# Attention with experts, then gated local-latent attention and two rotary transformer layers

A Trainium2 kernel in raw Bass, and a series of changes to it. Each change is traced through the code, then its result is given.

Each iteration merges up to three instruction streams per engine: a first attention layer with experts, the head of the next row, and a second part with windowed attention, latent attention and two rotary layers. `merge` interleaves the streams by the numbers they yield, and `paced` maps the first part's slots onto the second part's. Queries and keys are cut into three bfloat16 parts, spilled to DRAM scratch and loaded back as 72-row stacks plus two rows for the row maximum. `Banks` rotates matmul products over three PSUM banks and turns a plan into counts: `full` waits until a product is filled, `brought` gives the count at which an engine has emptied it, and `take` waits for the product three places earlier. Semaphores order everything else, and one `area` buffer is reused by stacks, parts and layer buffers.

## The inputs

The reference program's inputs, by name, type and shape:

~~~text
L0_attn_x: float32 [16, 512, 128]
L0_attn_w_att_val: float32 [16, 8, 8]
L0_attn_wv_w: float32 [128, 128]
L0_attn_wv_b: float32 [128]
L0_attn_out_w: float32 [128, 128]
L0_attn_out_b: float32 [128]
L0_ffn_W1: float32 [8, 128, 512]
L0_ffn_W2: float32 [8, 512, 128]
L0_ffn_Wg: float32 [128, 8]
L0_ffn_bg: float32 [8]
L1_attn_wq: float32 [128, 128]
L1_attn_wk: float32 [128, 128]
L1_attn_wv: float32 [128, 128]
L1_attn_wgq: float32 [128, 64]
L1_attn_wgk: float32 [128, 64]
L1_attn_wgv: float32 [128, 64]
L1_attn_r_out_w: float32 [64, 128]
L1_attn_gate_local_w: float32 [16, 8]
L1_attn_gate_remote_w: float32 [16, 8]
L1_attn_w_out: float32 [128, 128]
L1_ffn_wqkv: float32 [2, 128, 1536]
L1_ffn_q_scale: float32 [2, 64]
L1_ffn_k_scale: float32 [2, 64]
L1_ffn_wo: float32 [2, 512, 128]
L1_ffn_ln_g: float32 [2, 128]
L1_ffn_ln_b: float32 [2, 128]
L1_ffn_w1: float32 [2, 128, 682]
L1_ffn_b1: float32 [2, 682]
L1_ffn_w2: float32 [2, 341, 128]
L1_ffn_b2: float32 [2, 128]
~~~

## The kernel

This version passes the check below. Parts that the changes do not touch are left out, as marked.

~~~python
from contextlib import ExitStack
import numpy as np
import concourse.bass as bass
from concourse import mybir
ALU = mybir.AluOpType
ACT = mybir.ActivationFunctionType
AX = mybir.AxisListType
F32 = mybir.dt.float32
BF16 = mybir.dt.bfloat16
I32 = mybir.dt.int32
P = 128
B, T, E = 16, 512, 128
NT = T // P
H0, D0 = 16, 8
NX, HX = 8, 512
XC = HX // P
WIN = 32
LH, NL = 8, 64
POOL = T // NL
FH, FD, FW = 8, 64, 64
INNER = FH * FD
HID = int(E * 4 * 2 / 3)
HC = [(c, min(P, HID - c)) for c in range(0, HID, P)]
DEPTH = 2
UNITS = FH // 2 * NT
SPLIT = 3
STACK = SPLIT * SPLIT * D0
ROWS = STACK + 2
G = H0 // 4
LKEYS = P + WIN
FKEYS = P + FW
EPS = 1e-5
MASKED = -1e30
A_FIRST, A_MAX, A_PROJ, A_END, A_NEXT = 0, 13, 139, 173, 176
A_GROUP = (15, 37, 60, 84)
A_EXPERT = (110, 117, 124, 131, 144, 151, 158, 165)
EARLY = 4
A_KNOTS = (0, 15, 37, 60, 84, 108, 124, 140, 156, 172, 200)
PACE = (1, 10, 30, 50, 70, 88, 110, 140, 170, 200, 250)
B_AT = 9
LAYER = 110
LAYER_AT = B_AT + 79
UNIT = 1.8
QKV = 7
HEAD_SCALE = float(D0) ** -0.5
QK_SCALE = 8.0
RSQRT_MAGIC = float(0x5F3759DF)
# ... lines 48 to 81 left out
class Banks:
    def __init__(self, tiles, filled, emptied, plan):
        self.tiles, self.filled, self.emptied = tiles, filled, emptied
        self.number, self.outs = {}, {}
        count = dict.fromkeys(emptied, 0)
        self.plan = [product for product, _ in plan]
        for n, (product, engines) in enumerate(plan):
            assert product not in self.number, product
            self.number[product] = n
            for e in engines:
                count[e] += 1
            self.outs[product] = {e: (emptied[e], count[e]) for e in engines}
    def bank(self, product):
        return self.tiles[self.number[product] % len(self.tiles)]
    def made(self, product):
        return self.filled, self.number[product] + 1
    def brought(self, product, engine):
        return self.outs[product][engine]
    def take(self, pe, product):
        n = self.number[product] - len(self.tiles)
        for semaphore, value in self.outs[self.plan[n]].values() if n >= 0 else ():
            pe.wait_ge(semaphore, value)
        return self.bank(product)
    def full(self, eng, product):
        eng.wait_ge(*self.made(product))
        return self.bank(product)
def paced(stream):
    for slot in stream:
        yield float(np.interp(slot, A_KNOTS, PACE))
def merge(*streams):
    heads = [next(s, None) for s in streams]
    while any(h is not None for h in heads):
        n = min((h, i) for i, h in enumerate(heads) if h is not None)[1]
        heads[n] = next(streams[n], None)
def mixer_kernel(nc, x_in, att_w, wv0T, wv0_b, wo0T, wo0_b, W1, W2, Wg, bg, wq, wk, wv, wgqk, wgv,
# ... lines 117 to 119 left out
    with ctx:
        def sb(name, shape, dt=F32):
            return ctx.enter_context(nc.sbuf_tensor(name, shape, dt))
        sems = []
        def sem(name):
            sems.append(ctx.enter_context(nc.semaphore(name)))
            return sems[-1]
        banks = [ctx.enter_context(nc.psum_tensor(f"bank{i}", [P, T], F32)) for i in range(8)]
# ... lines 128 to 148 left out
        RING = 2
# ... lines 150 to 153 left out
        PR_A = 8
# ... lines 155 to 173 left out
        PR_B = 4
# ... lines 175 to 177 left out
        loc_b, rem_b = sb("loc_b", [P, NT, E]), sb("rem_b", [P, NT, NL])
        gate_b = sb("gate_b", [P, NT, 2, H0])
        mix_b, s_b = sb("mix_b", [P, T]), sb("s_b", [P, T])
        kT = sb("kT", [P, FH // 2, 2, T])
        V_f = sb("V_f", [P, NT, FH, FD + 1])
        ss, rn = sb("ss", [P, 2, FH]), sb("rn", [P, 2, 3, 2 * FH])
        nmax_f, mhi_f = sb("nmax_f", [P, NT, FH]), sb("mhi_f", [P, NT, FH], BF16)
        mparts_f, mT_f = sb("mparts_f", [P, NT, 2, FH]), sb("mT_f", [P, T], BF16)
        rden_f = sb("rden_f", [P, 2, 2])
        AREA = RING * 4 * T + LH * (T + NL) // 2 + 3 * T
        area, used = sb("area", [P, AREA]), [0]
        def take_area(words, rows=P):
            used[0] += words
            assert used[0] <= AREA, used
            return area[0:rows, used[0] - words:used[0]]
        Kst_b, Qst_b = (take_area(RING * 4 * T // 2, ROWS).bitcast(BF16).rearrange("p (r h t) -> p r h t", r=RING, t=T)
                        for _ in range(2))
        Qst_l = take_area(LH * T // 2, ROWS).bitcast(BF16).rearrange("p (h t) -> p h t", t=T)
        Kst_l = take_area(LH * NL // 2, ROWS).bitcast(BF16).rearrange("p (h t) -> p h t", t=NL)
        assert 3 * SPLIT * T // 2 <= used[0]
        parts_b = area[:, 0:3 * SPLIT * T // 2].bitcast(BF16).rearrange("p (w c t) -> p w c t", w=3, t=T)
        qkg_b = take_area(3 * T).rearrange("p (w t) -> p w t", t=T)
        used[0] = 0
        qk_raw, sq = (take_area(4 * INNER).rearrange("p (b a n) -> p b a n", b=2, a=2) for _ in range(2))
        cosp = prob_b[:].rearrange("p r t -> p (r t)").rearrange("p (b a n) -> p b a n", b=2, a=2)
        qT = take_area(FH // 2 * T).rearrange("p (c t) -> p c t", t=T)
        used[0] = 0
        oT_f = take_area(INNER // P * T).rearrange("p (c t) -> p c t", t=T)
        gelu_f, u_f = take_area(T), take_area(len(HC) * T).rearrange("p (c t) -> p c t", t=T)
        otok_f = sb("otok_f", [P, 2, NT, P])
        qk_rot = otok_f[:].rearrange("p c t d -> p (c t d)").rearrange("p (a n) -> p a n", a=2)
        def scratch(name, shape):
            return nc.dram_tensor(name, shape, BF16, kind="Internal").ap()
        dq_a, dk_a, dm_a = scratch("dq_a", [H0, SPLIT, D0, SPLIT, T]), scratch("dk_a", [H0, SPLIT, D0, SPLIT, T]), scratch("dm_a", [G, 8, T])
        dq_b, dk_b, dm_b = scratch("dq_b", [H0, SPLIT, D0, SPLIT, T]), scratch("dk_b", [H0, SPLIT, D0, SPLIT, T]), scratch("dm_b", [G, 8, T])
        dq_l, dk_l, dm_l = scratch("dq_l", [LH, SPLIT, D0, SPLIT, T]), scratch("dk_l", [LH, SPLIT, D0, SPLIT, NL]), scratch("dm_l", [16, T])
        acc_a, acc_b = banks[3], banks[7]
        s_weights, s_setup, s_zeroed = sem("weights"), sem("setup"), sem("zeroed")
        rotary = prob_a[:, 0:2, :].rearrange("p a t -> p (a t)").rearrange("p (a t d) -> p a t d", a=4, d=FD)
        with nc.Block() as block:
            @block.sync
            def _(sp):
                loads = [(ident[:], consts["ident"]), (ident_bf[:], consts["ident_bf"]),
                         (win_q[:], consts["win_q"]), (win_k[:], consts["win_k"]),
                         (band_q[:], consts["band_q"]), (band_k[:], consts["band_k"]),
                         (lat_q[:], consts["lat_q"].rearrange("p (t l) -> p t l", l=NL)), (lat_k[:], consts["lat_k"]),
                         (blocks[:], consts["blocks"]), (pick[:], consts["pick"].rearrange("p (h k) -> p h k", k=P)),
                         (rotary, consts["rotary"].rearrange("p (a t d) -> p a t d", a=4, d=FD)),
                         (att_c[:], att_w.rearrange("h d e -> (h d) e")), (wv0_s[:], wv0T), (wo0_s[:], wo0T),
                         (bv0[:], wv0_b.partition_broadcast(P)), (bo0[:], wo0_b.partition_broadcast(P)),
                         (Wg_s[:], Wg), (bg_s[:], bg.partition_broadcast(P)),
# ... lines 229 to 273 left out
                        for lo in (0, FD // 2):
                            hi = FD // 2 - lo
                            nc.vector.tensor_tensor(
                                rotf[:, l, 2 * a + 1, :, lo:lo + 32], rotary[:, 2 * a + 1, :, lo:lo + 32],
                                s[:, :, hi:hi + 32].to_broadcast([P, NT, 32]), ALU.mult)
        def engine_sems(p):
            return {e: sem(f"{p}_emptied_by_{e}") for e in ("act", "dve")}
        a_x_in, a_xn, a_split, a_spill = (sem(n) for n in ("a_x_in", "a_xn", "a_split", "a_spill"))
        a_stack = [sem(f"a_stack{g}") for g in range(G)]
        a_mparts, a_mspill, a_mrow = sem("a_mparts"), [sem(f"a_mspill{g}") for g in range(G)], [sem(f"a_mrow{g}") for g in range(G)]
        a_av, a_og, a_tanh, a_x1 = (sem(n) for n in ("a_av", "a_og", "a_tanh", "a_x1"))
        a_w = [sem("a_expert0"), sem("a_expert1")]
        a_filled, a_emptied = sem("a_filled"), engine_sems("a")
        h_filled, h_emptied = sem("h_filled"), engine_sems("h")
        a_dve_step = sem("a_dve_step")
        b_x, b_xn, b_pool, b_split, b_spill = (sem(n) for n in ("b_x", "b_xn", "b_pool", "b_split", "b_spill"))
        b_ones, b_lstack = sem("b_ones"), sem("b_lstack")
        b_stack = [sem(f"b_stack{g}") for g in range(G)]
        b_mparts, b_mspill, b_mrow = sem("b_mparts"), [sem(f"b_mspill{g}") for g in range(G)], [sem(f"b_mrow{g}") for g in range(G)]
        b_lmparts, b_lmspill, b_lmrow = sem("b_lmparts"), sem("b_lmspill"), sem("b_lmrow")
        b_av, b_og, b_gate, b_mix = (sem(n) for n in ("b_av", "b_og", "b_gate", "b_mix"))
        b_filled, b_emptied = sem("b_filled"), engine_sems("b")
        b_dve_step, b_pool_step = sem("b_dve_step"), sem("b_pool_step")
        f_sq, f_cos, f_turned, f_rot, f_mparts = (sem(n) for n in ("f_sq", "f_cos", "f_turned", "f_rot", "f_mparts"))
        f_x, f_norm, f_gelu = (sem(n) for n in ("f_x", "f_norm", "f_gelu"))
        b_tanh, b_out, b_stored = sem("b_tanh"), sem("b_out"), sem("b_stored")
        first = [[("first", g, j, t) for j in range(4) for t in range(NT)] for g in range(G)]
        second = [[("second", g, k, j) for k in range(NT) for j in range(4)] for g in range(G)]
        plan_head = [("xnT", ["act"]), ("xw", ["act"]), ("v", ["dve"]), ("logits", ["dve"])]
        plan_a = [(f, ["dve"]) for f in first[0]] + [(("mT", 0), ["act"])]
        def plan_experts(e0, e1):
            return sum(([(("hid", e, c), ["act"]) for c in range(XC)] + [(("y", e), ["dve"])] for e in range(e0, e1)), [])
# ... lines 306 to 352 left out
        BA = Banks(banks[0:3], a_filled, a_emptied, plan_a)
        BH = Banks(banks[0:3], h_filled, h_emptied, plan_head)
        BB = Banks(banks[4:7], b_filled, b_emptied, plan_b)
        def transposes(dst, src, n=E, inc=None):
            for t in range(NT):
                last = nc.tensor.transpose(dst[0:n, t * P:(t + 1) * P], src[:, t, :], ident[:])
            last.then_inc(inc, 1)
        def chain(eng, s):
            count = [0]
            def link(ins):
                count[0] += 1
                ins.then_inc(s, 1)
                eng.wait_ge(s, count[0])
            return link
        def rsqrt(link, v, y, t):
            link(nc.vector.tensor_scalar(y.bitcast(I32), v.bitcast(I32), 1, None, ALU.logical_shift_right))
            link(nc.vector.tensor_scalar(y.bitcast(I32), y.bitcast(I32), -1.0, RSQRT_MAGIC, ALU.mult, ALU.add))
            for _ in range(3):
                link(nc.vector.scalar_tensor_tensor(out=t, in0=v, scalar=-0.5, in1=y, op0=ALU.mult, op1=ALU.mult))
                link(nc.vector.tensor_tensor(t, t, y, ALU.mult))
                link(nc.vector.scalar_tensor_tensor(out=y, in0=t, scalar=1.5, in1=y, op0=ALU.add, op1=ALU.mult))
        def layernorm(link, src, dst, stats, mv, rs, inc):
# ... lines 375 to 379 left out
            link(last)
            link(nc.vector.tensor_scalar(rs[:, 0, :], mv[:, :, 1], EPS, None, ALU.add))
            rsqrt(link, rs[:, 0, :], rs[:, 1, :], rs[:, 2, :])
            for t in range(NT):
                last = nc.vector.tensor_scalar(dst[:, t, :], src[:, t, :], mv[:, t, 0:1], rs[:, 1, t:t + 1],
                                               ALU.subtract, ALU.mult)
            last.then_inc(inc, 1)
        def split(link, src, res, parts, inc):
            link(nc.vector.tensor_copy(parts[0], src))
            link(nc.vector.tensor_tensor(res, src, parts[0], ALU.subtract))
            link(nc.vector.tensor_copy(parts[1], res))
            link(nc.vector.tensor_tensor(res, res, parts[1], ALU.subtract))
            nc.vector.tensor_copy(parts[2], res).then_inc(inc, 1)
        def split_max(link, nmax, mhi, parts, inc):
            link(nc.vector.tensor_copy(mhi, nmax))
            nc.vector.tensor_copy(parts[0], mhi)
            nc.vector.tensor_tensor(parts[1], nmax, mhi, ALU.subtract).then_inc(inc, 1)
        def spill(sp, parts_q, parts_k, dq, dk, s):
            for i in range(SPLIT):
                sp.dma_start(dq[:, i, :, 0:SPLIT - i, :], parts_q[:, i:SPLIT, :]).then_inc(s, 16)
                if i:
                    sp.dma_start(dq[:, i, :, SPLIT - i:SPLIT, :], parts_q[:, 0:i, :]).then_inc(s, 16)
                sp.dma_start(dk[:, i], parts_k).then_inc(s, 16)
        SPILLED, STACKED = 8 * 16, 2 * 16
        def load_stack(sp, dq, dk, h, n, Qst, Kst, s):
            for stack, d in ((Qst, dq), (Kst, dk)):
                sp.dma_start(stack[0:STACK], d[h:h + n].rearrange("h i d c t -> (i d c) h t")).then_inc(s, 16)
        def max_to_stack(sp, mT, dm, Qst, spilled, landed):
            sp.dma_start(dm, mT).then_inc(spilled, 16)
            sp.wait_ge(spilled, 16)
            sp.dma_start(Qst[STACK:ROWS, :, :], dm.rearrange("(a h) t -> a h t", a=2)).then_inc(landed, 16)
        def a_stack_load(sp, g):
            load_stack(sp, dq_a, dk_a, 4 * g, 4, Qst_a[:, g % RING], Kst_a[:, g % RING], a_stack[g])
        def head_sync(sp, b, after_body):
            yield A_NEXT
            if after_body:
                sp.wait_ge(a_x1, 1)
            sp.dma_start(x_a[:], x_in[b, :, :].rearrange("o (n p) f -> p (o n) f", p=P)).then_inc(a_x_in, 16)
            yield A_NEXT + 12
            sp.wait_ge(a_split, 1)
            spill(sp, parts_a[:, 1], parts_a[:, 0], dq_a, dk_a, a_spill)
            sp.wait_ge(a_spill, SPILLED)
            for g in range(RING):
                a_stack_load(sp, g)
            for g in range(RING):
                sp.wait_ge(a_stack[g], STACKED)
        def a_sync(sp):
            def experts(e0, e1):
                for e in range(e0, e1):
                    yield A_EXPERT[e] - 9
                    if e >= 2:
                        sp.wait_ge(*BA.made(("y", e - 2)))
                    sp.dma_start(W1_s[:, e % 2, :], W1[e]).then_inc(a_w[e % 2], 16)
                    sp.dma_start(W2_s[:, e % 2], W2[e].rearrange("(c p) d -> p c d", p=P)).then_inc(a_w[e % 2], 16)
# ... lines 434 to 459 left out
        def a_tensor(pe):
            def first_pass(g, n):
                _, _, j, t = f = first[g][n]
                if n == 0 and g >= RING:
                    pe.wait_ge(a_stack[g], STACKED)
                nc.tensor.matmul(BA.take(pe, f)[:], Qst_a[0:STACK, g % RING, j, t * P:(t + 1) * P],
                                 Kst_a[0:STACK, g % RING, j, :], start=True, stop=True).then_inc(a_filled, 1)
            def max_rows(g):
                pe.wait_ge(a_mparts, g + 1)
                transposes(BA.take(pe, ("mT", g)), mparts_a[:, g].rearrange("p t a j -> p t (a j)"), 8, a_filled)
            def values(g, k):
                pe.wait_ge(*BA.brought(("second", g, k, 3), "act"))
                if k == 0:
                    if g:
                        pe.wait_ge(a_og, g)
                for j in range(4):
                    last = nc.tensor.matmul(acc_a[32 * j:32 * j + D0 + 1, :], V_a[:, k, 4 * g + j, :],
                                            prob_a[:, (4 * k + j) % PR_A, :], start=(k == 0), stop=(k == NT - 1))
                last.then_inc(a_av, 1)
# ... lines 479 to 529 left out
        def head_scalar(act):
            yield A_NEXT + 3
            for n, product in enumerate(("xnT", "xw")):
                nc.scalar.activation(kq_a[:, n, :], BH.full(act, product)[:], ACT.Copy).then_inc(h_emptied["act"], 1)
                if n == 0:
                    yield A_NEXT + 5
        def a_scalar(act):
            def bring(product, dst, func=ACT.Copy, rows=P, **kw):
                nc.scalar.activation(dst, BA.full(act, product)[0:rows, :], func, **kw).then_inc(a_emptied["act"], 1)
            def experts(e0, e1):
                for e in range(e0, e1):
                    for c in range(XC):
                        yield A_EXPERT[e] + c
                        if c == 0:
                            if e:
                                act.wait_ge(*BA.made(("y", e - 1)))
                            else:
                                act.wait_ge(a_av, 4 * G)
                        bring(("hid", e, c), hid_a[:, c, :], ACT.Gelu_apprx_tanh)
# ... lines 549 to 573 left out
        def head_vector(dve, link):
# ... lines 575 to 580 left out
            nc.vector.tensor_tensor(V_a[:, :, :, 0:D0], ps[:].rearrange("p (t h d) -> p t h d", t=NT, d=D0),
                                    bv0[:].rearrange("p (h d) -> p h d", d=D0).unsqueeze(1)
                                    .to_broadcast([P, NT, H0, D0]), ALU.add).then_inc(emptied, 1)
            ps = BH.full(dve, "logits")
            nc.vector.tensor_tensor(lg_a[:], ps[:, 0:NT * NX].rearrange("p (t e) -> p t e", e=NX),
                                    bg_s[:].unsqueeze(1).to_broadcast([P, NT, NX]), ALU.add).then_inc(emptied, 1)
            dve.wait_ge(*BH.brought("logits", "dve"))
            link(nc.vector.tensor_reduce(out=mx_a[:], in_=lg_a[:], op=ALU.max, axis=AX.X))
# ... lines 589 to 597 left out
        def a_vector(dve, link, beside_b):
            emptied = a_emptied["dve"]
            def first_pass(g, n):
                _, _, j, t = f = first[g][n]
                nc.vector.tensor_reduce(out=nmax_a[:, g, t, j:j + 1], in_=BA.full(dve, f)[:], op=ALU.max, axis=AX.X,
                                        negate=True).then_inc(emptied, 1)
            def max_parts(g):
                dve.wait_ge(*BA.brought(first[g][-1], "dve"))
                split_max(link, nmax_a[:, g], mhi_a[:, g], [mparts_a[:, g, :, p, :] for p in range(2)], a_mparts)
            def experts(e0, e1):
                for e in range(e0, e1):
# ... lines 609 to 612 left out
                    for t in range(NT):
# ... lines 614 to 616 left out
                        else:
                            last = nc.vector.scalar_tensor_tensor(out=y, in0=src, scalar=hot, in1=y, op0=ALU.mult, op1=ALU.add)
                    last.then_inc(emptied, 1)
            for n in range(16):
                yield A_FIRST + 0.7 * n
# ... lines 622 to 624 left out
            for g in range(G):
# ... lines 626 to 635 left out
                nc.vector.tensor_tensor(otok_a[:, :, 32 * g:32 * g + 32].rearrange("p t (j d) -> p t j d", d=D0),
                                        ps[:, :, :, 0:D0], rden_a[:].unsqueeze(3).to_broadcast([P, NT, 4, D0]),
                                        ALU.mult).then_inc(emptied, 1)
            yield from experts(0, EARLY)
            yield A_PROJ + 3
            tiles = "p (t e) -> p t e"
            ps = BA.full(dve, "proj")
            nc.vector.tensor_tensor(s_a[:].rearrange(tiles, e=E), ps[:].rearrange(tiles, e=E),
                                    bo0[:].unsqueeze(1).to_broadcast([P, NT, E]), ALU.add).then_inc(emptied, 1)
            yield from experts(EARLY, NX)
            yield A_END + 1
            dve.wait_ge(a_tanh, 1)
            link(nc.vector.scalar_tensor_tensor(out=th_a[:], in0=th_a[:], scalar=1.0, in1=y_a[:], op0=ALU.add, op1=ALU.mult))
            link(nc.vector.tensor_tensor(th_a[:], th_a[:], s_a[:], ALU.mult))
            if beside_b:
                dve.wait_ge(b_x, 1)
            nc.vector.scalar_tensor_tensor(out=x1_a[:].rearrange("p t e -> p (t e)"), in0=th_a[:], scalar=0.5,
                                           in1=x_a[:].rearrange("p t e -> p (t e)"), op0=ALU.mult, op1=ALU.add).then_inc(a_x1, 1)
        def b_sync(sp, b):
            yield 4
            sp.wait_ge(b_split, 1)
            spill(sp, parts_b[:, 0], parts_b[:, 1], dq_b, dk_b, b_spill)
            spill(sp, parts_b[0:64, 2], parts_b[64:P, 2, :, 0:NL], dq_l, dk_l, b_spill)
            sp.wait_ge(b_spill, 2 * SPILLED)
            def stack(g):
                load_stack(sp, dq_b, dk_b, 4 * g, 4, Qst_b[:, g % RING], Kst_b[:, g % RING], b_stack[g])
            stack(0)
            sp.dma_start(Kst_b[STACK:ROWS].rearrange("p r h t -> p (r h t)"), consts["ones_bf"]).then_inc(b_ones, 16)
            sp.dma_start(Kst_l[STACK:ROWS].rearrange("p h t -> p (h t)"), consts["ones_bf"][:, 0:LH * NL]).then_inc(b_ones, 16)
            load_stack(sp, dq_l, dk_l, 0, LH, Qst_l, Kst_l, b_lstack)
            stack(1)
            yield B_AT + 11
            sp.wait_ge(*BB.brought(("mT", 0), "act"))
            max_to_stack(sp, mT_b[:, 0, :], dm_b[0], Qst_b[:, 0], b_mspill[0], b_mrow[0])
            sp.wait_ge(*BB.brought("lmT", "act"))
            max_to_stack(sp, mT_l[:], dm_l, Qst_l, b_lmspill, b_lmrow)
            for g in range(G):
                if g + 1 < G:
                    yield B_AT + 23 + 12 * g
                    sp.wait_ge(*BB.made(bsecond[g][-1]))
                    if g + RING < G:
                        stack(g + RING)
                    sp.wait_ge(*BB.brought(("mT", g + 1), "act"))
                    max_to_stack(sp, mT_b[:, (g + 1) % 2, :], dm_b[g + 1], Qst_b[:, (g + 1) % RING], b_mspill[g + 1], b_mrow[g + 1])
            yield LAYER_AT + LAYER * DEPTH + 4
            sp.wait_ge(b_out, 1)
            sp.dma_start(out[b, :, :].rearrange("o (n p) f -> p (o n) f", p=P), x_f[:]).then_inc(b_stored, 16)
            sp.wait_ge(b_stored, 16)
        def b_gpsimd(pool):
            yield 0
            nc.gpsimd.tensor_copy(x_b[:], x1_a[:]).then_inc(b_x, 1)
            for l in range(DEPTH):
                for t in range(NT):
# ... lines 689 to 702 left out
                    pool.wait_ge(f_cos, n + 1)
                    nc.gpsimd.tensor_tensor(cosp[:, t % 2], cosp[:, t % 2], sq[:, t % 2], ALU.add).then_inc(f_turned, 1)
        def b_tensor(pe):
            yield 1
            pe.wait_ge(b_xn, 1)
            transposes(BB.take(pe, "xnT"), xn_b, inc=b_filled)
            yield 2
# ... lines 710 to 716 left out
            last.then_inc(b_filled, 1)
            pe.wait_ge(b_pool, 1)
            nc.tensor.matmul(BB.take(pe, "gv")[:, 0:NL], pool_b[:].rearrange("p a l -> p (a l)"), wgv_s[:],
                             start=True, stop=True).then_inc(b_filled, 1)
# ... lines 721 to 726 left out
            def first_pass(g, n):
                _, _, t, hp = f = bfirst[g][n]
                if n == 0:
                    pe.wait_ge(b_stack[g], STACKED)
                skip = WIN if t == 0 else 0
                nk = LKEYS - skip
# ... lines 733 to 740 left out
            def max_rows(g):
                pe.wait_ge(b_mparts, g + 1)
                transposes(BB.take(pe, ("mT", g)), mparts_b[:, g].rearrange("p t a j -> p t (a j)"), 8, b_filled)
# ... lines 744 to 761 left out
            for t in range(NT):
                yield B_AT + 9 + t / 4
                if t == 0:
                    pe.wait_ge(b_lstack, STACKED)
                ps = BB.take(pe, ("lfirst", t))
                nc.tensor.matmul(ps[:], ident_bf[:], lat_q[:, t, :].unsqueeze(1).to_broadcast([P, LH, NL]), start=True, stop=False)
# ... lines 768 to 774 left out
            for g in range(G):
                for n in range(8):
# ... lines 777 to 779 left out
                    if n == 0:
                        pe.wait_ge(b_mrow[g], 16)
                        pe.wait_ge(b_ones, 32)
                    _, _, k, hp = s = bsecond[g][n]
                    nq = min(LKEYS, T - k * P)
# ... lines 785 to 840 left out
                def queries_keys_T(t):
                    pe.wait_ge(f_rot, NT * l + t + 1)
                    for a in range(2):
                        ps = BB.take(pe, ("qkT", l, t, a))
                        for c in range(FH // 2):
                            last = nc.tensor.transpose(ps[:, c * P:(c + 1) * P], qk_rot[:, a, c * P:(c + 1) * P], ident[:])
                        last.then_inc(b_filled, 1)
# ... lines 848 to 951 left out
        def b_scalar(act):
            def bring(product, dst, func=ACT.Copy, rows=slice(0, P), cols=slice(0, T), last=True, **kw):
                ins = nc.scalar.activation(dst, BB.full(act, product)[rows, cols], func, **kw)
                if last:
                    ins.then_inc(b_emptied["act"], 1)
            def shifted(product):
                bring(product, hT[0:64, :], rows=slice(0, 64), last=False)
                bring(product, hT[64:P, 1:T], rows=slice(64, P), cols=slice(0, T - 1))
# ... lines 960 to 971 left out
            for a in range(2):
                half = slice(64 * a, 64 * a + 64)
                last = nc.scalar.activation(V_l[half, :, 16 * a:16 * a + D0],
                                            ps[half, 0:NL].rearrange("p (u a d) -> p u a d", a=2, d=D0)[:, :, a, :], ACT.Copy)
            last.then_inc(b_emptied["act"], 1)
            ps = BB.full(act, "gates")
            nc.scalar.activation(gate_b[:].rearrange("p t g h -> p (t g h)"), ps[:, 0:P], ACT.Tanh,
                                 scale=0.5).then_inc(b_emptied["act"], 1)
            yield B_AT + 9
            bring(("mT", 0), mT_b[:, 0, :], rows=slice(0, 8))
            yield B_AT + 11
            bring("lmT", mT_l[:], rows=slice(0, 2 * LH))
            for g in range(G):
                for n in range(8):
                    yield B_AT + 13 + 12 * g + n
                    if n % 2 == 0 and 4 * g + n // 2 >= 2:
                        act.wait_ge(b_av, 4 * g + n // 2 - 1)
                    nq = min(LKEYS, T - n // 2 * P)
                    if g == 0 and n == 0:
                        act.wait_ge(b_split, 1)
                    bring(bsecond[g][n], prob_b[:, n % PR_B, 0:2 * nq], ACT.Exp, cols=slice(0, 2 * nq), scale=HEAD_SCALE)
                yield B_AT + 21 + 12 * g
                if g + 1 < G:
                    if g >= 1:
                        act.wait_ge(b_mspill[g - 1], 16)
                    bring(("mT", g + 1), mT_b[:, (g + 1) % 2, :], rows=slice(0, 8))
                act.wait_ge(b_av, 4 * g + 4)
                if g:
                    act.wait_ge(*BB.made(("oT", g - 1)))
                nc.scalar.activation(og_b[:], acc_b[:], ACT.Copy).then_inc(b_og, 1)
            for u in range(4):
                yield B_AT + 63 + u
                bring(("lsecond", u), prob_b[:, u, :], ACT.Exp, scale=HEAD_SCALE)
            yield B_AT + 67
            act.wait_ge(b_av, 4 * G + 1)
# ... lines 1007 to 1017 left out
                def queries_keys_T(t):
                    ps = BB.full(act, ("qkT", l, t, 0))
                    nc.scalar.activation(qT[:, :, t * P:(t + 1) * P], ps[:].rearrange("p (c q) -> p c q", q=P), ACT.Copy)\
                        .then_inc(b_emptied["act"], 1)
                    ps = BB.full(act, ("qkT", l, t, 1))
                    for a in range(2):
                        half = slice(64 * a, 64 * a + 64)
                        last = nc.scalar.activation(kT[half, :, a, t * P:(t + 1) * P],
                                                    ps[half, :].rearrange("p (c q) -> p c q", q=P), ACT.Copy)
                    last.then_inc(b_emptied["act"], 1)
# ... lines 1028 to 1067 left out
            act.wait_ge(f_x, 2 * DEPTH)
            nc.scalar.activation(mix_b[:], x_f[:].rearrange("p t e -> p (t e)"), ACT.Tanh, scale=0.5).then_inc(b_tanh, 1)
        def b_vector(dve):
            link = chain(dve, b_dve_step)
            emptied = b_emptied["dve"]
            yield 0
            dve.wait_ge(b_x, 1)
            layernorm(link, x_b, xn_b, stats_b, mv_b, rs_b, b_xn)
            yield 1
            dve.wait_ge(*BB.brought("xnT", "act"))
            link(nc.vector.tensor_reduce(out=psum_l[:, 0, :], in_=xnT_b[:].rearrange("p (l t) -> p l t", t=POOL), op=ALU.add,
                                         axis=AX.X))
            for a in range(2):
                last = nc.vector.tensor_scalar(pool_b[:, a, :], psum_l[:, 0, :], 1.0 / POOL, None, ALU.mult)
            last.then_inc(b_pool, 1)
            yield 2
            ps = BB.full(dve, "gqk")
            nc.vector.tensor_reduce(out=psum_l[64:P, 1, :], in_=ps[64:P, :].rearrange("p (l t) -> p l t", t=POOL), op=ALU.add,
                                    axis=AX.X).then_inc(emptied, 1)
            dve.wait_ge(*BB.brought("gqk", "dve"))
            nc.vector.memset(qkg_b[64:P, 2, NL:T], 0.0)
            link(nc.vector.tensor_scalar(qkg_b[64:P, 2, 0:NL], psum_l[64:P, 1, :], 1.0 / POOL, None, ALU.mult))
            yield 3
            dve.wait_ge(*BB.brought("gqk", "act"))
            split(link, qkg_b[:], res_b, [parts_b[:, :, c, :] for c in range(SPLIT)], b_split)
            dve.wait_ge(*BB.brought("gates", "act"))
            g2 = gate_b[:].rearrange("p t g h -> p (t g h)")
            nc.vector.tensor_scalar(g2, g2, 0.5, 0.5, ALU.mult, ALU.add).then_inc(b_gate, 1)
            def first_pass(g, n):
                _, _, t, hp = f = bfirst[g][n]
                nk = LKEYS - (WIN if t == 0 else 0)
                nc.vector.tensor_reduce(out=nmax_b[:, g, t, 2 * hp:2 * hp + 2],
                                        in_=BB.full(dve, f)[:, 0:2 * nk].rearrange("p (a k) -> p a k", a=2),
                                        op=ALU.max, axis=AX.X, negate=True).then_inc(emptied, 1)
            def max_parts(g):
                dve.wait_ge(*BB.brought(bfirst[g][-1], "dve"))
                split_max(link, nmax_b[:, g], mhi_b[:, g], [mparts_b[:, g, :, p, :] for p in range(2)], b_mparts)
            for n in range(8):
                yield B_AT + n
                first_pass(0, n)
            yield B_AT + 8
            max_parts(0)
            for t in range(NT):
                yield B_AT + 9 + t / 4
                nc.vector.tensor_reduce(out=nmax_l[:, t, :], in_=BB.full(dve, ("lfirst", t))[:].rearrange("p (h l) -> p h l", l=NL),
                                        op=ALU.max, axis=AX.X, negate=True).then_inc(emptied, 1)
            yield B_AT + 10
            dve.wait_ge(*BB.brought(("lfirst", NT - 1), "dve"))
            split_max(link, nmax_l[:], mhi_l[:], [mparts_l[:, :, p, :] for p in range(2)], b_lmparts)
            for g in range(G):
# ... lines 1118 to 1128 left out
                nc.vector.tensor_tensor(loc_b[:, :, 32 * g:32 * g + 32].rearrange("p t (j d) -> p t j d", d=D0),
                                        ps[:, :, :, 0:D0], rden.unsqueeze(3).to_broadcast([P, NT, 4, D0]),
                                        ALU.mult).then_inc(emptied, 1)
                dve.wait_ge(*BB.brought(("oT", g), "dve"))
            yield B_AT + 68
            ps = BB.full(dve, "loT")[:].rearrange("p (n s) -> p n s", s=16)
            link(nc.vector.reciprocal(rden_b[:], ps[:, :, D0]))
            nc.vector.tensor_tensor(rem_b[:].rearrange("p t (h d) -> p (t h) d", d=D0), ps[:, :, 0:D0],
                                    rden_b[:].unsqueeze(2).to_broadcast([P, NT * LH, D0]), ALU.mult).then_inc(emptied, 1)
            yield B_AT + 70
            dve.wait_ge(b_gate, 1)
            heads = "p t (h d) -> p t h d"
            def gate(g):
                return gate_b[:, :, g, :].unsqueeze(3).to_broadcast([P, NT, H0, D0])
            loc = loc_b[:].rearrange(heads, d=D0)
            link(nc.vector.tensor_tensor(loc, loc, gate(0), ALU.mult))
            nc.vector.tensor_tensor(mix_b[:].rearrange("p (t h d) -> p t h d", t=NT, d=D0),
                                    BB.full(dve, "rproj")[:].rearrange("p (t h d) -> p t h d", t=NT, d=D0),
                                    gate(1), ALU.mult).then_inc(emptied, 1)
            dve.wait_ge(*BB.brought("rproj", "dve"))
            nc.vector.tensor_tensor(mix_b[:], mix_b[:], loc_b[:].rearrange("p t e -> p (t e)"), ALU.add).then_inc(b_mix, 1)
            flat = "p t e -> p (t e)"
            for l in range(DEPTH):
                s0 = LAYER_AT + LAYER * l
                def normalised(t):
                    n = NT * l + t
                    if n:
                        dve.wait_ge(*BB.made(("qkT", (n - 1) // NT, (n - 1) % NT, 1)))
                    dve.wait_ge(f_turned, n + 1)
                    nc.vector.tensor_tensor(qk_rot.rearrange("p a (h d) -> p (a h) d", d=FD),
                                            cosp[:, t % 2].rearrange("p a (h d) -> p (a h) d", d=FD),
                                            rn[:, t % 2, 1, :].unsqueeze(2).to_broadcast([P, 2 * FH, FD]), ALU.mult).then_inc(f_rot, 1)
                    dve.wait_ge(f_rot, n + 1)
                for t in range(NT):
# ... lines 1163 to 1165 left out
                    nc.vector.tensor_reduce(out=ss[:], in_=sq[:, t % 2].rearrange("p a (h d) -> p a h d", d=FD), op=ALU.add,
                                            axis=AX.X).then_inc(f_sq, 1)
                    for a in range(2):
                        last = nc.vector.tensor_tensor(cosp[:, t % 2, a, :].rearrange("p (h d) -> p h d", d=FD),
# ... lines 1170 to 1181 left out
                for t in range(NT):
                    for c in range(FH // 2):
                        yield s0 + 34 + 4 * t + c
                        nk = FKEYS - (FW if t == 0 else 0)
                        nc.vector.tensor_reduce(out=nmax_f[:, t, 2 * c:2 * c + 2],
                                                in_=BB.full(dve, ("ffirst", l, t, c))[:, 0:2 * nk].rearrange("p (a k) -> p a k", a=2),
                                                op=ALU.max, axis=AX.X, negate=True).then_inc(emptied, 1)
                yield s0 + 50.5
                dve.wait_ge(*BB.brought(("ffirst", l, NT - 1, FH // 2 - 1), "dve"))
                split_max(link, nmax_f[:], mhi_f[:], [mparts_f[:, :, p, :] for p in range(2)], f_mparts)
                for n in range(UNITS):
# ... lines 1193 to 1198 left out
                    nc.vector.tensor_tensor(otok_f[:, c % 2, k, :].rearrange("p (a d) -> p a d", a=2), ps[:, :, 0:FD],
                                            rden_f[:, n % 2].unsqueeze(2).to_broadcast([P, 2, FD]), ALU.mult).then_inc(emptied, 1)
                    if n:
                        dve.wait_ge(*BB.brought(("fav", l, n - 1), "dve"))
                yield s0 + 87
                x_in_l = xn_b if l == 0 else x_f
                nc.vector.tensor_tensor(x_f[:].rearrange(flat), BB.full(dve, ("fwo", l))[:], x_in_l[:].rearrange(flat),
                                        ALU.add).then_inc(emptied, 1)
                yield s0 + 91
                ps = BB.full(dve, ("fback", l))
                layernorm(link, ps[:].rearrange("p (t e) -> p t e", e=E), xn_b, stats_b, mv_b, rs_b, emptied)
                yield s0 + 93
                nc.vector.tensor_scalar(xnT_b[:], BB.full(dve, ("fnT", l))[:], lng_s[:, l:l + 1], lnb_s[:, l:l + 1],
                                        ALU.mult, ALU.add).then_inc(emptied, 1)
                for c, (c0, n) in enumerate(HC):
                    yield s0 + 95 + 2 * c
                    dve.wait_ge(*BB.brought(("fg", l, c), "act"))
                    nc.vector.scalar_tensor_tensor(out=u_f[0:n, c, :], in0=BB.full(dve, ("fa", l, c))[0:n, :],
                                                   scalar=b1_s[0:n, l, 0, c:c + 1], in1=gelu_f[0:n, :],
                                                   op0=ALU.add, op1=ALU.mult).then_inc(emptied, 1)
                yield s0 + 103
                nc.vector.tensor_tensor(x_f[:].rearrange(flat), BB.full(dve, ("fw2", l))[:], x_f[:].rearrange(flat),
                                        ALU.add).then_inc(emptied, 1)
                dve.wait_ge(*BB.brought(("fw2", l), "dve"))
                nc.vector.tensor_tensor(x_f[:], x_f[:], b2_s[:, l, :].unsqueeze(1).to_broadcast([P, NT, E]), ALU.add)\
# ... lines 1224 to 1231 left out
            nc.vector.scalar_tensor_tensor(out=x_f[:].rearrange(flat), in0=mix_b[:], scalar=0.5, in1=x_b[:].rearrange(flat),
                                           op0=ALU.mult, op1=ALU.add).then_inc(b_out, 1)
        lo, hi = min(s.num for s in sems), max(s.num for s in sems)
        def clear_all():
            nc.multi_engine_barrier(list(nc.engines), sems_to_clear=range(lo, hi + 1))
        def iteration(body, row_next, row_b):
            def streams(a, head, b):
                return merge(*([paced(a)] if body else []), *([paced(head)] if row_next is not None else []), *([b] if row_b is not None else []))
            with nc.Block() as block:
                @block.sync
                def _(sp):
                    streams(a_sync(sp), head_sync(sp, row_next, body), b_sync(sp, row_b))
                @block.gpsimd
                def _(pool):
                    if row_b is not None:
                        merge(b_gpsimd(pool))
                @block.tensor
                def _(pe):
                    streams(a_tensor(pe), head_tensor(pe, body), b_tensor(pe))
                @block.scalar
                def _(act):
                    streams(a_scalar(act), head_scalar(act), b_scalar(act))
                @block.vector
                def _(dve):
                    link = chain(dve, a_dve_step)
                    streams(a_vector(dve, link, row_b is not None), head_vector(dve, link), b_vector(dve))
# ... lines 1258 to 1265 left out
_SAME = {"att_w": "L0_attn_w_att_val", "wv0_b": "L0_attn_wv_b", "wo0_b": "L0_attn_out_b", "W1": "L0_ffn_W1",
# ... lines 1267 to 1271 left out
def kernel(**inputs):
# ... lines 1273 to 1281 left out
    def dram(name, array):
        arrays[name] = np.ascontiguousarray(array)
        return nc.dram_tensor(name, array.shape, mybir.dt.from_np(array.dtype), kind="ExternalInput").ap()
    aps = {n: dram(f"in_{n}", v) for n, v in laid.items()}
    const_aps = {n: dram(f"const_{n}", v) for n, v in consts.items()}
    out = nc.dram_tensor("out_0", (B, T, E), F32, kind="ExternalOutput").ap()
# ... lines 1288 to 1291 left out
~~~

## The check

Each version is built for the chip and then run in the instruction-level simulator with its race detector on. The run must end, and the outputs must be finite and agree with the reference within bounds. A version can fail by a data race (a PSUM bank conflict among them), a semaphore race, a deadlock, NaN or inf, wrong values, a read of memory that it has not written, or a refusal by the build. The simulator fills memory that was never written with NaN and refuses most reads of bytes that still belong to an earlier tile.

## Change 1, to the kernel above

This one passes the check and is taken as given; a later change starts from it.

~~~diff
--- before.py
+++ after.py
@@ -194,8 +194,8 @@
                         for _ in range(2))
         Qst_l = take_area(LH * T // 2, ROWS).bitcast(BF16).rearrange("p (h t) -> p h t", t=T)
         Kst_l = take_area(LH * NL // 2, ROWS).bitcast(BF16).rearrange("p (h t) -> p h t", t=NL)
-        assert 3 * SPLIT * T // 2 <= used[0]
-        parts_b = area[:, 0:3 * SPLIT * T // 2].bitcast(BF16).rearrange("p (w c t) -> p w c t", w=3, t=T)
+        assert 2 * SPLIT * T // 2 <= used[0]
+        parts_b = area[:, 0:2 * SPLIT * T // 2].bitcast(BF16).rearrange("p (w c t) -> p w c t", w=2, t=T)
         qkg_b = take_area(3 * T).rearrange("p (w t) -> p w t", t=T)
         used[0] = 0
         qk_raw, sq = (take_area(4 * INNER).rearrange("p (b a n) -> p b a n", b=2, a=2) for _ in range(2))
@@ -205,6 +205,7 @@
         oT_f = take_area(INNER // P * T).rearrange("p (c t) -> p c t", t=T)
         gelu_f, u_f = take_area(T), take_area(len(HC) * T).rearrange("p (c t) -> p c t", t=T)
         otok_f = sb("otok_f", [P, 2, NT, P])
+        parts_l = otok_f[:].rearrange("p c t d -> p (c t d)")[:, 0:SPLIT * T // 2].bitcast(BF16).rearrange("p (c t) -> p c t", t=T)
         qk_rot = otok_f[:].rearrange("p c t d -> p (c t d)").rearrange("p (a n) -> p a n", a=2)
         def scratch(name, shape):
             return nc.dram_tensor(name, shape, BF16, kind="Internal").ap()
@@ -286,7 +287,7 @@
         a_filled, a_emptied = sem("a_filled"), engine_sems("a")
         h_filled, h_emptied = sem("h_filled"), engine_sems("h")
         a_dve_step = sem("a_dve_step")
-        b_x, b_xn, b_pool, b_split, b_spill = (sem(n) for n in ("b_x", "b_xn", "b_pool", "b_split", "b_spill"))
+        b_x, b_xn, b_pool, b_split, b_spill, b_lspill = (sem(n) for n in ("b_x", "b_xn", "b_pool", "b_split", "b_spill", "b_lspill"))
         b_ones, b_lstack = sem("b_ones"), sem("b_lstack")
         b_stack = [sem(f"b_stack{g}") for g in range(G)]
         b_mparts, b_mspill, b_mrow = sem("b_mparts"), [sem(f"b_mspill{g}") for g in range(G)], [sem(f"b_mrow{g}") for g in range(G)]
@@ -655,11 +656,14 @@
             yield 4
             sp.wait_ge(b_split, 1)
             spill(sp, parts_b[:, 0], parts_b[:, 1], dq_b, dk_b, b_spill)
-            spill(sp, parts_b[0:64, 2], parts_b[64:P, 2, :, 0:NL], dq_l, dk_l, b_spill)
-            sp.wait_ge(b_spill, 2 * SPILLED)
+            sp.wait_ge(b_spill, SPILLED)
             def stack(g):
                 load_stack(sp, dq_b, dk_b, 4 * g, 4, Qst_b[:, g % RING], Kst_b[:, g % RING], b_stack[g])
             stack(0)
+            yield 5
+            sp.wait_ge(b_split, 2)
+            spill(sp, parts_l[0:64], parts_l[64:P, :, 0:NL], dq_l, dk_l, b_lspill)
+            sp.wait_ge(b_lspill, SPILLED)
             sp.dma_start(Kst_b[STACK:ROWS].rearrange("p r h t -> p (r h t)"), consts["ones_bf"]).then_inc(b_ones, 16)
             sp.dma_start(Kst_l[STACK:ROWS].rearrange("p h t -> p (h t)"), consts["ones_bf"][:, 0:LH * NL]).then_inc(b_ones, 16)
             load_stack(sp, dq_l, dk_l, 0, LH, Qst_l, Kst_l, b_lstack)
@@ -988,7 +992,7 @@
                         act.wait_ge(b_av, 4 * g + n // 2 - 1)
                     nq = min(LKEYS, T - n // 2 * P)
                     if g == 0 and n == 0:
-                        act.wait_ge(b_split, 1)
+                        act.wait_ge(b_split, 2)
                     bring(bsecond[g][n], prob_b[:, n % PR_B, 0:2 * nq], ACT.Exp, cols=slice(0, 2 * nq), scale=HEAD_SCALE)
                 yield B_AT + 21 + 12 * g
                 if g + 1 < G:
@@ -1084,12 +1088,15 @@
             ps = BB.full(dve, "gqk")
             nc.vector.tensor_reduce(out=psum_l[64:P, 1, :], in_=ps[64:P, :].rearrange("p (l t) -> p l t", t=POOL), op=ALU.add,
                                     axis=AX.X).then_inc(emptied, 1)
+            yield 3
+            dve.wait_ge(*BB.brought("k", "act"))
+            split(link, qkg_b[:, 0:2], res_b[:, 0:2], [parts_b[:, :, c, :] for c in range(SPLIT)], b_split)
+            yield 3.5
             dve.wait_ge(*BB.brought("gqk", "dve"))
             nc.vector.memset(qkg_b[64:P, 2, NL:T], 0.0)
             link(nc.vector.tensor_scalar(qkg_b[64:P, 2, 0:NL], psum_l[64:P, 1, :], 1.0 / POOL, None, ALU.mult))
-            yield 3
             dve.wait_ge(*BB.brought("gqk", "act"))
-            split(link, qkg_b[:], res_b, [parts_b[:, :, c, :] for c in range(SPLIT)], b_split)
+            split(link, qkg_b[:, 2], res_b[:, 2], [parts_l[:, c, :] for c in range(SPLIT)], b_split)
             dve.wait_ge(*BB.brought("gates", "act"))
             g2 = gate_b[:].rearrange("p t g h -> p (t g h)")
             nc.vector.tensor_scalar(g2, g2, 0.5, 0.5, ALU.mult, ALU.add).then_inc(b_gate, 1)
~~~

## Change 2, to the kernel above

~~~diff
--- before.py
+++ after.py
@@ -208,9 +208,9 @@
         qk_rot = otok_f[:].rearrange("p c t d -> p (c t d)").rearrange("p (a n) -> p a n", a=2)
         def scratch(name, shape):
             return nc.dram_tensor(name, shape, BF16, kind="Internal").ap()
-        dq_a, dk_a, dm_a = scratch("dq_a", [H0, SPLIT, D0, SPLIT, T]), scratch("dk_a", [H0, SPLIT, D0, SPLIT, T]), scratch("dm_a", [G, 8, T])
-        dq_b, dk_b, dm_b = scratch("dq_b", [H0, SPLIT, D0, SPLIT, T]), scratch("dk_b", [H0, SPLIT, D0, SPLIT, T]), scratch("dm_b", [G, 8, T])
-        dq_l, dk_l, dm_l = scratch("dq_l", [LH, SPLIT, D0, SPLIT, T]), scratch("dk_l", [LH, SPLIT, D0, SPLIT, NL]), scratch("dm_l", [16, T])
+        dq_a, dk_a, dm_a = scratch("dq_a", [SPLIT, P, SPLIT, T]), scratch("dk_a", [P, SPLIT, T]), scratch("dm_a", [G, 8, T])
+        dq_b, dk_b, dm_b = scratch("dq_b", [SPLIT, P, SPLIT, T]), scratch("dk_b", [P, SPLIT, T]), scratch("dm_b", [G, 8, T])
+        dq_l, dk_l, dm_l = scratch("dq_l", [SPLIT, 64, SPLIT, T]), scratch("dk_l", [64, SPLIT, NL]), scratch("dm_l", [16, T])
         acc_a, acc_b = banks[3], banks[7]
         s_weights, s_setup, s_zeroed = sem("weights"), sem("setup"), sem("zeroed")
         rotary = prob_a[:, 0:2, :].rearrange("p a t -> p (a t)").rearrange("p (a t d) -> p a t d", a=4, d=FD)
@@ -396,14 +396,17 @@
             nc.vector.tensor_tensor(parts[1], nmax, mhi, ALU.subtract).then_inc(inc, 1)
         def spill(sp, parts_q, parts_k, dq, dk, s):
             for i in range(SPLIT):
-                sp.dma_start(dq[:, i, :, 0:SPLIT - i, :], parts_q[:, i:SPLIT, :]).then_inc(s, 16)
+                sp.dma_start(dq[i, :, 0:SPLIT - i, :], parts_q[:, i:SPLIT, :]).then_inc(s, 16)
                 if i:
-                    sp.dma_start(dq[:, i, :, SPLIT - i:SPLIT, :], parts_q[:, 0:i, :]).then_inc(s, 16)
-                sp.dma_start(dk[:, i], parts_k).then_inc(s, 16)
-        SPILLED, STACKED = 8 * 16, 2 * 16
+                    sp.dma_start(dq[i, :, SPLIT - i:SPLIT, :], parts_q[:, 0:i, :]).then_inc(s, 16)
+            sp.dma_start(dk, parts_k).then_inc(s, 16)
+        SPILLED, STACKED = 6 * 16, 6 * 16
         def load_stack(sp, dq, dk, h, n, Qst, Kst, s):
-            for stack, d in ((Qst, dq), (Kst, dk)):
-                sp.dma_start(stack[0:STACK], d[h:h + n].rearrange("h i d c t -> (i d c) h t")).then_inc(s, 16)
+            for i in range(SPLIT):
+                r = slice(i * SPLIT * D0, (i + 1) * SPLIT * D0)
+                rows = slice(h * D0, (h + n) * D0)
+                sp.dma_start(Qst[r, :, :], dq[i, rows].rearrange("(h d) c t -> (d c) h t", d=D0)).then_inc(s, 16)
+                sp.dma_start(Kst[r, :, :], dk[rows].rearrange("(h d) c t -> (d c) h t", d=D0)).then_inc(s, 16)
         def max_to_stack(sp, mT, dm, Qst, spilled, landed):
             sp.dma_start(dm, mT).then_inc(spilled, 16)
             sp.wait_ge(spilled, 16)
@@ -657,11 +660,11 @@
             spill(sp, parts_b[:, 0], parts_b[:, 1], dq_b, dk_b, b_spill)
             spill(sp, parts_b[0:64, 2], parts_b[64:P, 2, :, 0:NL], dq_l, dk_l, b_spill)
             sp.wait_ge(b_spill, 2 * SPILLED)
+            sp.dma_start(Kst_b[STACK:ROWS].rearrange("p r h t -> p (r h t)"), consts["ones_bf"]).then_inc(b_ones, 16)
+            sp.dma_start(Kst_l[STACK:ROWS].rearrange("p h t -> p (h t)"), consts["ones_bf"][:, 0:LH * NL]).then_inc(b_ones, 16)
             def stack(g):
                 load_stack(sp, dq_b, dk_b, 4 * g, 4, Qst_b[:, g % RING], Kst_b[:, g % RING], b_stack[g])
             stack(0)
-            sp.dma_start(Kst_b[STACK:ROWS].rearrange("p r h t -> p (r h t)"), consts["ones_bf"]).then_inc(b_ones, 16)
-            sp.dma_start(Kst_l[STACK:ROWS].rearrange("p h t -> p (h t)"), consts["ones_bf"][:, 0:LH * NL]).then_inc(b_ones, 16)
             load_stack(sp, dq_l, dk_l, 0, LH, Qst_l, Kst_l, b_lstack)
             stack(1)
             yield B_AT + 11
~~~

The DRAM scratch layouts change so that the key parts are spilled once, `load_stack` issues six DMAs, and the ones rows are loaded before `stack(0)`. Two things are to be checked: whether the rows of `Qst` and `Kst` pair the same parts and dimensions as before, and whether the new `SPILLED` and `STACKED` equal the increments issued on each semaphore that is waited on.

The old load put stack row i·24 + d·3 + c from `"h i d c t -> (i d c) h t"`. The new one fills `slice(i * SPLIT * D0, (i + 1) * SPLIT * D0)`, 24 rows, with `"(h d) c t -> (d c) h t"`, which is again row i·24 + d·3 + c. For queries `dq[i]` still holds part i + c where c < 3 − i and part c − (3 − i) otherwise. For keys the old `dk[:, i]` held the same `parts_k` for every i, so reading one `dk` three times gives equal rows. The latent case uses 64 rows, eight heads of eight.

`spill` now issues 1 + 2 + 2 query DMAs and one key DMA: six, or 96. `a_spill` gets one call and `b_spill` two, matching `SPILLED` and `2 * SPILLED`. `load_stack` issues 3 × 2 = 6 DMAs, matching `STACKED`, and each group has its own semaphore.

The ones DMAs write rows 72:74 and the loads rows 0:72, so they share no bytes. They still stand behind the `b_spill` wait that ends the reads of `parts_b`, and two of them make the full 32 on `b_ones`.

Verdict: it passes the check.

Result: the version passed the check.

## Change 3, on top of change 2

~~~diff
--- before.py
+++ after.py
@@ -665,6 +665,8 @@
             def stack(g):
                 load_stack(sp, dq_b, dk_b, 4 * g, 4, Qst_b[:, g % RING], Kst_b[:, g % RING], b_stack[g])
             stack(0)
+            sp.dma_start(Kst_b[STACK:ROWS].rearrange("p r h t -> p (r h t)"), consts["ones_bf"]).then_inc(b_ones, 16)
+            sp.dma_start(Kst_l[STACK:ROWS].rearrange("p h t -> p (h t)"), consts["ones_bf"][:, 0:LH * NL]).then_inc(b_ones, 16)
             load_stack(sp, dq_l, dk_l, 0, LH, Qst_l, Kst_l, b_lstack)
             stack(1)
             yield B_AT + 11
~~~

A second pair of ones DMAs into `Kst_b[STACK:ROWS]` and `Kst_l[STACK:ROWS]` is issued after `stack(0)`, beside the pair already issued before it. Two things are to be checked: whether the two writes to the same rows are ordered against each other, and whether the wait for 32 on `b_ones` means that all ones DMAs have landed before the tensor engine reads.

In the version it starts from, `sp` issues one DMA into `Kst_b[STACK:ROWS]` and one into `Kst_l[STACK:ROWS]` before `stack(0)`. The new lines issue the same two destinations again after it. Between the pairs stand only the six load DMAs of `stack(0)`; no `sp.wait_ge` names `b_ones`. The Trainium skill's page "DMA: Bandwidth & Descriptors" states that writes of successive DMAs on one queue may finish out of order, and that a kernel author orders them by a wait on the full completion count. The two writes to rows 72:74 of `Kst_b` are therefore unordered, a data race.

On `b_ones` four DMAs now add 64, yet the tensor engine waits for 32. Each destination has two partitions, so by the same page two engines post and the sequencer writes the other 14 at once. Three issued DMAs give 42 with no data landed.

The double write is met first, because the tensor engine's wait also needs `b_mrow[0]`, which `sp` raises later. Both writes carry the same ones, so their order alone would not hurt a chip.

Verdict: it fails with a data race.

Result: the version failed with a data race.

~~~text
RaceCondition: Single-core race (core 0)
WRITE(area) without proper synchronization with prior op WRITE(area) that updates b_ones to 16, but this WRITE only waited on b_ones >= 0. Both are SDMA packets (numbered per (queue, engine) ring, over the whole run, in the order their producers registered them): prior is packets on HWDGE queue of SP (qSPDynamicHW) engines 0,1 (#145 on engine 0); current is packets on HWDGE queue of SP (qSPDynamicHW) engines 0,1 (#153 on engine 0): same ring (engine 0), but no packet from #145 up to (not including) #153 carries DMB or WB, and a bit on the later packet itself orders nothing before it. Remedy: D [cut]
[cut]
~~~

## Change 4, on top of change 1

~~~diff
--- before.py
+++ after.py
@@ -992,7 +992,7 @@
                         act.wait_ge(b_av, 4 * g + n // 2 - 1)
                     nq = min(LKEYS, T - n // 2 * P)
                     if g == 0 and n == 0:
-                        act.wait_ge(b_split, 2)
+                        act.wait_ge(b_split, 1)
                     bring(bsecond[g][n], prob_b[:, n % PR_B, 0:2 * nq], ACT.Exp, cols=slice(0, 2 * nq), scale=HEAD_SCALE)
                 yield B_AT + 21 + 12 * g
                 if g + 1 < G:
~~~

The scalar engine's wait on `b_split` before the first `Exp` into `prob_b` is lowered from 2 to 1. Two things are to be checked: whether the waits through `b_sync`, `b_mrow[0]` and `b_filled` place the second `split` before that `Exp`, and whether the bytes of `prob_b` it writes are free of pending uses of `res_b`.

In the version it starts from, `b_sync` issues `sp.wait_ge(b_split, 2)`, spills `parts_l`, waits for `b_lspill` at `SPILLED`, and only then issues the two ones DMAs, 16 each on `b_ones`. `max_to_stack` for group 0, which raises `b_mrow[0]`, is issued by `sp` later still. The tensor engine's second pass for `g` equal to 0 starts behind `pe.wait_ge(b_mrow[g], 16)` and `pe.wait_ge(b_ones, 32)`. The first `Exp` goes through `bring`, whose `BB.full` waits on `b_filled` at the number of `bsecond[0][0]`. So second split, `sp`, tensor engine and scalar engine form one chain of waits, and the `Exp` lies behind a `b_split` of 2 whatever its own wait says.

The increment to 2 is attached to `nc.vector.tensor_copy(parts[2], res)` of the second split, the last read of `res_b` there. The first split's last read gave the increment to 1. Both are complete before the ones DMAs are issued, so the bytes of `prob_b` have no use of `res_b` pending. Later `Exp` instructions follow on the scalar engine's strict FIFO.

Verdict: it passes the check.

Result: the version passed the check.
